# A change to a kernel

A Trainium2 kernel in raw Bass. Each change is traced through the code before it is run; then its result is given, and at the end why.

## The inputs

From the reference program:

~~~python
kernel_name = 'mk_audio_tower_d2_tok_audfeat4096_r4_3700bc'
~~~

The reference program's inputs, by name, type and shape:

~~~text
x: float32 [16, 64, 2048]
L0_tok_conv_in_w: float32 [128, 64, 7]
L0_tok_dw_w: float32 [128, 1, 5]
L0_tok_dw_b: float32 [128]
L0_tok_pw_w: float32 [128, 128, 1]
L0_tok_gn1_w: float32 [128]
L0_tok_gn1_b: float32 [128]
L0_tok_gn2_w: float32 [128]
L0_tok_gn2_b: float32 [128]
L0_attn_Wq: float32 [4096, 1024]
L0_attn_Wk: float32 [1024, 1024]
L0_attn_Wv: float32 [1024, 1024]
L0_attn_Wo: float32 [1024, 4096]
L0_ffn_route_w: float32 [8, 1024]
L0_ffn_A: float32 [8, 16, 1024]
L0_ffn_Bw: float32 [8, 1024, 16]
L1_ffn_W: float32 [1024, 1024]
L1_ffn_b: float32 [1024]
L1_ffn_Wq: float32 [256, 1024]
L1_ffn_Wk: float32 [256, 1024]
L1_ffn_A: float32 [8, 16, 1024]
L1_ffn_Bm: float32 [8, 1024, 16]
~~~

## The kernel

This version passes the check below. Parts that the changes do not touch are left out, as marked.

~~~python
from contextlib import ExitStack
import concourse.bass as bass
from concourse import mybir
F32 = mybir.dt.float32
F32R = mybir.dt.float32r
I32 = mybir.dt.int32
ALU = mybir.AluOpType
ACT = mybir.ActivationFunctionType
AX = mybir.AxisListType
P = 128
NB = 16
C_IN = 64
T_IN = 2048
L = 1024
KT = L // P
BANK = 512
EPS = 1e-5
TAPS, PAD = 7, 3
PAIRS = (TAPS + 1) // 2
DW, DW_PAD = 5, 2
RSQRT_SEED = 0x5F3759DF
NEWTON = 3
RSQRT_LINKS = 3 + NEWTON * 3
class Links:
    def __init__(self, engine, sem, base):
        self.engine, self.sem, self.base, self.n = engine, sem, base, 0
    def __call__(self, ins):
# ... lines 28 to 37 stand in the diff
        link(e.scalar_tensor_tensor(out=y, in0=t, scalar=1.5, in1=y, op0=ALU.add, op1=ALU.mult))
def row(ap3, i):
    return ap3[:, bass.ds(i, 1), :].rearrange("p a n -> p (a n)")
def landing(nc, ctx, name, shape):
    with nc.sbuf_tensor(f"{name}_raw", shape, F32) as raw:
        pass
    return raw, ctx.enter_context(nc.sbuf_tensor(name, shape, F32R))
def early(i, n):
    return isinstance(i, int) and i < n
# ... lines 47 to 52 left out
def after(engine, sem, count):
    if not early(count, 1):
        engine.wait_ge(sem, count + 1)
# ... lines 56 to 70 left out
QB = NB // QUARTERS
QT = QB * P
TILES = 2 + HEADS
SCALE = float(D) ** -0.5
TILE_AT = (0, 2, 3, 4, 5, 1)
VALUES = TILES - 1
class WeightStage:
# ... lines 78 to 81 left out
    def load(self, sp, g, j):
        src = self.w_qkv[bass.ds(g, 1), TILE_AT[j], :, :].rearrange("a p n -> (a p) n")
        sp.dma_start(self.buffers[j % 2][:, :], src).then_inc(self.landed[j % 2], 16)
class QuarterRows:
    LINKS = 3 * QB + 1 + RSQRT_LINKS + 1
    UNITS = 2 * QB
    def __init__(self, nc, ctx, h, ident):
        def sb(n, shape, dt=F32):
            return ctx.enter_context(nc.sbuf_tensor(f"qr_{n}", shape, dt))
        def sem(n):
            return ctx.enter_context(nc.semaphore(f"qr_{n}"))
# ... lines 93 to 96 left out
        self.st, self.mv = sb("st", [P, QB, 2, 6]), sb("mv", [P, QB, 2])
        self.var, self.tmp, self.root, self.rstd, self.shift = (
            sb(n, [P, QB]) for n in ("var", "tmp", "root", "rstd", "shift"))
# ... lines 100 to 103 left out
        self.hi_done, self.lo_done = sem("xhi_done"), sem("xlo_done")
        prime(nc, [self.norm, self.normed, self.turned, self.hi_done, self.lo_done])
    def stats(self, dve, qt, link, b):
        for c in range(2):
            link(dve.bn_stats(self.st[:, b, c, :], row(self.h, qt * QB + b)[:, c * BANK:(c + 1) * BANK]))
    def coefficients(self, dve, link):
        for b in range(QB):
            dve.memset(self.dummy[:, :], 0.0)
            link(dve.bn_aggr(self.mv[:, b, :], self.st[:, b, :, :]))
        link(dve.tensor_scalar(self.var[:, :], self.mv[:, :, 1], EPS, None, ALU.add))
        rsqrt(dve, self.root[:, :], self.var[:, :], self.tmp[:, :], link)
    def keep(self, dve, link, rstd, shift):
        dve.tensor_scalar(rstd, self.root[:, :], 1.0, None, ALU.mult)
        link(dve.scalar_tensor_tensor(out=shift, in0=self.mv[:, :, 0], scalar=-1.0, in1=self.root[:, :],
                                      op0=ALU.mult, op1=ALU.mult))
        assert link.n == self.LINKS
    def normalize(self, act, qt, b):
        after(act, self.norm, (qt + 1) * self.LINKS)
        if b >= 2:
# ... lines 123 to 134 stand in the diff
                                        self.ident[:, :])
                last.then_inc(self.turned, 1)
    def high(self, act, qt, banks, b):
        for c in range(2):
            after(act, self.turned, qt * self.UNITS + 2 * b + c + 1)
            act.copy(self.x_hi[:, c * KT // 2:(c + 1) * KT // 2, b * P:(b + 1) * P],
                     banks[:, c, :].rearrange("p (k t) -> p k t", t=P)).then_inc(self.hi_done, 1)
    def low(self, dve, qt, banks, b):
        for c in range(2):
            after(dve, self.hi_done, qt * self.UNITS + 2 * b + c + 1)
            tiles, cols = slice(c * KT // 2, (c + 1) * KT // 2), slice(b * P, (b + 1) * P)
            dve.tensor_tensor(self.x_lo[:, tiles, cols], banks[:, c, :].rearrange("p (k t) -> p k t", t=P),
                              self.x_hi[:, tiles, cols].bitcast(F32), ALU.subtract).then_inc(self.lo_done, 1)
def conv_stage(nc, h, ident, ones_mean, x, conv_w, dw_w, chan, pw_wT, rows, w_stage):
    XW = T_IN + 2 * PAD + 2
    XE = XW // 2
    T2 = T_IN // 2
# ... lines 152 to 157 stand in the diff
        def sem(name):
            return ctx.enter_context(nc.semaphore(name))
        x_in = [sb(f"cv_x{i}", [P, XW]) for i in range(2)]
        x_hi = [sb(f"cv_xhi{i}", [P, XE], F32R) for i in range(2)]
        x_lo = [sb(f"cv_xlo{i}", [P, XE], F32R) for i in range(2)]
        raw = [sb(f"cv_raw{i}", [P, 2, T2]) for i in range(2)]
        g = sb("cv_g", [P, 2, GW])
        tap_0 = sb("cv_tap0", [P, T2])
        y = [sb(f"cv_y{i}", [P, T2]) for i in range(2)]
        cw_hi = sb("cv_whi", [P, 2 * PAIRS * P], F32R)
        cw, cw_lo = landing(nc, ctx, "cv_wlo", [P, 2 * PAIRS * P])
        pw = sb("cv_pw", [P, P])
# ... lines 170 to 176 stand in the diff
        cp = ctx.enter_context(nc.psum_tensor("cv_cp", [P, NCH, BANK], F32))
        pp = ctx.enter_context(nc.psum_tensor("cv_pp", [P, 2, BANK], F32))
        sp = ctx.enter_context(nc.psum_tensor("cv_sp", [P, BANK], F32))
        cw_loaded, rest_loaded, pads = sem("cv_cw_loaded"), sem("cv_rest_loaded"), sem("cv_pads")
        w_hi_done, w_lo_done = sem("cv_whi_d"), sem("cv_wlo_d")
# ... lines 182 to 188 stand in the diff
        gelu1, tap_done, dw_acc = sem("cv_gelu1"), sem("cv_tap_done"), sem("cv_dw_acc")
        pw_done, gelu2 = sem("cv_pw_done"), sem("cv_gelu2")
        HEAD_LINKS = 2
# ... lines 192 to 208 stand in the diff
        with nc.Block() as block:
            @block.sync
            def _(sp_):
                sp_.dma_start(cw[:, 0:PAIRS * P], conv_w).then_inc(cw_loaded, 16)
                sp_.dma_start(cw[C_IN:P, PAIRS * P:2 * PAIRS * P], conv_w[0:C_IN, :]).then_inc(cw_loaded, 16)
                sp_.dma_start(cw[0:C_IN, (PAIRS + 1) * P:2 * PAIRS * P],
# ... lines 215 to 217 left out
                def body(it, par, on):
                    if not on(0):
                        return
                    if early(it, 1):
                        sp_.wait_ge(pads, 1)
                    if not early(it, 2):
                        sp_.wait_ge(xlo_done, it - 1)
                    src = x[bass.ds(it, 1), :, :].rearrange("b c t -> (b c) t")
                    sp_.dma_start(x_in[par][0:C_IN, PAD:PAD + T_IN], src).then_inc(x_loaded[par], 16)
                    sp_.dma_start(x_in[par][C_IN:P, PAD - 1:PAD - 1 + T_IN], src).then_inc(x_loaded[par], 16)
                    if early(it, 1):
# ... lines 229 to 234 left out
            def _(pool):
# ... lines 236 to 240 left out
                def split_in(i, par):
                    pool.wait_ge(xhi_done, i + 1)
                    if not early(i, 2):
                        pool.wait_ge(conv_done, (i - 1) * NCH)
                    pool.tensor_tensor(x_lo[par][:, :], even(par), x_hi[par][:, :].bitcast(F32),
                                       ALU.subtract).then_inc(xlo_done, 1)
                def body(it, par, on):
# ... lines 248 to 254 stand in the diff
            @block.scalar
            def _(act):
                act.wait_ge(cw_loaded, 64)
                act.copy(cw_hi[:, :], cw[:, :]).then_inc(w_hi_done, 1)
                def split_in(i, par):
                    act.wait_ge(x_loaded[par], (i // 2 + 1) * 32)
                    if not early(i, 2):
                        act.wait_ge(conv_done, (i - 1) * NCH)
                    act.copy(x_hi[par][:, :], even(par)).then_inc(xhi_done, 1)
                def evacuate(it, par, r):
# ... lines 265 to 272 stand in the diff
                        split_in(0, 0)
# ... lines 274 to 282 stand in the diff
                        act.activation(row(h, it - 4), pp[:, :, :], ACT.Gelu,
                                       bias=shift[:, 1:2], scale=scale[:, 1:2]).then_inc(gelu2, 1)
                    if on(2):
                        if not early(it, 3):
                            act.wait_ge(dw_acc, (it - 2) * DW_LINKS)
                        act.activation(g[:, :, 1:1 + T2], raw[par][:, :, :], ACT.Gelu,
                                       bias=shift[:, 0:1], scale=scale[:, 0:1]).then_inc(gelu1, 1)
# ... lines 290 to 303 stand in the diff
                steps(act, body)
            @block.vector
# ... lines 306 to 322 stand in the diff
                    dve.wait_ge(mean_mm, 2 * it - 1)
                    dve.tensor_copy(mean[:, :], sp[:, 0:2])
                    link(dve.tensor_tensor(dev[:, :], mv[:, :, 0], sp[:, 0:2], ALU.subtract))
# ... lines 326 to 339 stand in the diff
                    dve.tensor_tensor(shift[:, :], gamma_beta[:, :, 1], tmp[:, :], ALU.subtract).then_inc(coef, 1)
                def taps(i, par, which):
                    link = Links(dve, dw_acc, i * DW_LINKS + which[0] - 1)
                    acc = y[par][:, :]
                    if which[0] == 1:
                        dve.wait_ge(tap_done, i + 1)
                        if not early(i, 2):
                            dve.wait_ge(pw_done, i - 1)
                    for k in which:
                        link(dve.scalar_tensor_tensor(out=acc, in0=g[:, k % 2, k // 2:k // 2 + T2],
                                                      scalar=dww[:, k:k + 1], in1=tap_0[:, :] if k == 1 else acc,
# ... lines 351 to 381 stand in the diff
            def _(pe):
                pe.wait_ge(w_lo_done, 1)
                def conv(i, par, c):
                    r, at = c // 2, c % 2 * BANK
                    if not early(i, 1):
                        pe.wait_ge(raw_done, (i - 1) * 2 + r + 1)
                    if c == 0:
                        pe.wait_ge(xhi_done, i + 1)
                    for s in range(PAIRS):
                        w = slice((r * PAIRS + s) * P, (r * PAIRS + s + 1) * P)
                        cols = slice(at + s, at + s + BANK)
                        pe.matmul(cp[:, c, :], cw_hi[:, w], x_hi[par][:, cols], start=(s == 0), stop=False)
                        pe.matmul(cp[:, c, :], cw_lo[:, w], x_hi[par][:, cols], start=False, stop=False)
                    if c == 0:
                        pe.wait_ge(xlo_done, i + 1)
                    for s in range(PAIRS):
                        w = slice((r * PAIRS + s) * P, (r * PAIRS + s + 1) * P)
                        cols = slice(at + s, at + s + BANK)
                        last = pe.matmul(cp[:, c, :], cw_hi[:, w], x_lo[par][:, cols], start=False,
                                         stop=(s == PAIRS - 1))
                    last.then_inc(conv_done, 1)
                def average(it, on, which):
                    if not (on(1) or on(3)):
# ... lines 405 to 413 stand in the diff
                        pe.wait_ge(chain, (it - 1) * CHAIN_LINKS + MIDDLE_LINKS)
                    src = mv[:, :, 0] if which == 0 else dev[:, :]
                    pe.matmul(sp[:, 0:2], ones_mean[:, :], src, start=True, stop=True).then_inc(mean_mm, 1)
                def pointwise(i, par):
                    pe.wait_ge(dw_acc, (i + 1) * DW_LINKS)
                    if not early(i, 1):
                        pe.wait_ge(gelu2, i)
                    for c in range(2):
                        cols = slice(c * BANK, (c + 1) * BANK)
                        last = pe.matmul(pp[:, c, :], pw[:, :], y[par][:, cols], start=True, stop=True)
                    last.then_inc(pw_done, 1)
                def body(it, par, on):
# ... lines 426 to 437 stand in the diff
                    if on(0):
                        conv(it, par, 3)
                    average(it, on, 1)
                steps(pe, body)
def attention_stage(nc, h, ident, w_o, rope, rows, w_stage, next_rstd, next_shift):
    ROPED = TILES - 1
    with ExitStack() as ctx:
        def sb(name, shape, dt=F32):
            return ctx.enter_context(nc.sbuf_tensor(name, shape, dt))
        def sem(name):
            return ctx.enter_context(nc.semaphore(name))
        def psum(name):
            return ctx.enter_context(nc.psum_tensor(name, [P, BANK], F32))
# ... lines 451 to 470 left out
        proj = ctx.enter_context(nc.psum_tensor("at_proj", [P, 2, BANK], F32))
# ... lines 472 to 474 left out
        out = ctx.enter_context(nc.psum_tensor("at_out", [P, 2, BANK], F32))
# ... lines 476 to 491 left out
        def steps(e, first, step):
            first()
            step(0, -1, 1, False, 2, False)
            def quarter(qt, more):
                with e.Fori(0, KV // 2 - 1) as pair:
                    step(qt, pair * 2, 0, True, 2, False)
                    step(qt, pair * 2 + 1, 1, True, 2, False)
# ... lines 499 to 501 left out
            with e.Fori(1, QUARTERS - 1) as qt:
# ... lines 503 to 508 left out
        def wrapped(g):
            return g % KV if isinstance(g, int) else g
# ... lines 511 to 525 left out
        def before_turn(g, nxt):
            return isinstance(g, int) and g == KV - 2 and nxt == 2
        assert TILES % 2 == 0 and HEADS % 2 == 0
        with nc.Block() as block:
# ... lines 530 to 532 left out
            def _(sp):
                def load_o(s, g, r):
                    src = w_o[bass.ds(wrapped(g), 1), r, :, :].rearrange("a p n -> (a p) n")
                    sp.dma_start(o_stage[r % 2][:, :], src).then_inc(o_staged[r % 2], 16)
# ... lines 537 to 557 left out
            def _(act):
                def split_w(s, j):
                    act.wait_ge(w_stage.landed[j % 2], (s * (TILES // 2) + j // 2 + 1) * 16)
                    if not (isinstance(s, int) and s == 0 and j < 2):
                        after(act, proj_done, tile_at(s, j) - 1)
                    act.copy(w_hi[j % 2][:, :], w_stage.buffers[j % 2][:, :]).then_inc(whi_done, 1)
                def split_o(s, r):
# ... lines 565 to 567 left out
                    act.copy(wo_hi[:, r, :], o_stage[r % 2][:, :]).then_inc(wohi_done, 1)
                def first():
                    split_w(0, 0)
                def soft(n, b):
                    after(act, ntop_done, n + 1)
                    after(act, pT_mm, n)
                    for r in range(HEADS):
                        last = act.activation(probs[:, r, :], sc[b % 2][:, r * P:(r + 1) * P], ACT.Exp,
                                              bias=ntop[:, r:r + 1], scale=SCALE, accum_out=total[:, r:r + 1])
                    last.then_inc(exp_done, 1)
                def pT_out(n):
                    after(act, pT_mm, n + 1)
                    after(act, ov_mm, n)
                    act.copy(pT_hi[:, :], tp[:, :]).then_inc(phi_done, 1)
                def o_split(n):
                    after(act, ov_mm, n + 1)
                    after(act, out_mm, n)
                    act.copy(o_hi[:, :], ov[:, :]).then_inc(ohi_done, 1)
                def v_out(s):
                    after(act, proj_done, tile_at(s, VALUES) + 1)
                    act.copy(vT[:, :], proj[:, VALUES % 2, :]).then_inc(vT_done, 1)
                def v_rows(s):
                    after(act, v_turned, s + 1)
                    act.copy(v_hi[:, :, :], tp[:, :].rearrange("p (b d) -> p b d", d=D)).then_inc(vhi_done, 1)
                def step(qt, g, par, att, nxt, turn):
# ... lines 593 to 604 left out
                    if turn:
                        rows.high(act, qt + 1, proj, 0)
                        soft(n, 0)
                        rows.normalize(act, qt + 1, 2)
                        rows.high(act, qt + 1, proj, 1)
                        pT_out(n)
                        soft(n + 1, 1)
                        rows.normalize(act, qt + 1, 3)
                        rows.high(act, qt + 1, proj, 2)
                        pT_out(n + 1)
                        rows.high(act, qt + 1, proj, 3)
# ... lines 616 to 652 left out
            def _(dve):
                def rope_out(s, par, j):
                    n = s * ROPED + j
                    src = proj[:, j % 2, :]
                    dst = kT[par][:, :] if j == 0 else qT[par][:, j - 1, :]
                    HD = D // 2
# ... lines 659 to 666 left out
                    low, high = slice(0, HD), slice(HD, P)
# ... lines 668 to 672 left out
                    dve.tensor_tensor(dst, dst, turned[:, :], ALU.add).then_inc(roped, 1)
                def top_of(n, b):
# ... lines 675 to 678 left out
                    dve.tensor_scalar(ntop[:, :], top[:, :], -SCALE, None, ALU.mult).then_inc(ntop_done, 1)
                def normalize(n):
                    after(dve, exp_done, n + 1)
                    dve.reciprocal(rtotal[:, :], total[:, :]).then_inc(rtotal_done, 1)
                    after(dve, rtotal_done, n + 1)
                    dve.tensor_tensor(probs[:, :, :], probs[:, :, :],
                                      rtotal[:, :].rearrange("p (r a) -> p r a", a=1).to_broadcast([P, HEADS, P]),
                                      ALU.mult).then_inc(probs_done, 1)
# ... lines 687 to 705 left out
                def add(qt, n, b, nxt):
# ... lines 707 to 709 left out
                    dve.tensor_tensor(hb, hb, part, ALU.add).then_inc(added, 1)
                def step(qt, g, par, att, nxt, turn):
# ... lines 712 to 720 left out
                    stats = turn_next or for_next_stage
# ... lines 722 to 810 left out
            def _(pe):
# ... lines 812 to 849 left out
                def outputs(s, n, b, nxt):
# ... lines 851 to 855 left out
                    banks = out_banks(b, nxt)
# ... lines 857 to 902 left out
class Rows:
    LINKS = 3 + RSQRT_LINKS + 1
    def __init__(self, nc, ctx, name, h, ident, split=True):
        def sb(n, shape, dt=F32):
            return ctx.enter_context(nc.sbuf_tensor(f"{name}_{n}", shape, dt))
        def sem(n):
            return ctx.enter_context(nc.semaphore(f"{name}_{n}"))
# ... lines 910 to 916 left out
        self.st = sb("st", [P, GROUP, 2, 6])
        self.mv = sb("mv", [P, GROUP, 2])
        self.var, self.tmp, self.root = (sb(n, [P, GROUP]) for n in ("var", "tmp", "root"))
        self.rstd, self.shift = sb("rstd", [P, GROUP]), sb("shift", [P, GROUP])
# ... lines 921 to 926 left out
        self.lo_done = sem("xlo_done")
        self.sems = [self.norm, self.normed, self.turned, self.hi_done, self.lo_done]
    def stats(self, dve, group, tiles):
        for i in tiles:
            hb = row(self.h, group * GROUP + i)
            for c in range(2):
                last = dve.bn_stats(self.st[:, i, c, :], hb[:, c * BANK:(c + 1) * BANK])
        if GROUP - 1 in tiles:
            self.coefficients(dve, group, last)
    def coefficients(self, dve, group, last):
        link = Links(dve, self.norm, group * self.LINKS + 1)
        link(last)
        dve.memset(self.dummy[:, :], 0.0)
        for i in range(GROUP):
            last = dve.bn_aggr(self.mv[:, i, :], self.st[:, i, :, :])
        link(last)
        link(dve.tensor_scalar(self.var[:, :], self.mv[:, :, 1], EPS, None, ALU.add))
        rsqrt(dve, self.root[:, :], self.var[:, :], self.tmp[:, :], link)
        after(dve, self.normed, group * GROUP)
        dve.tensor_copy(self.rstd[:, :], self.root[:, :])
        link(dve.scalar_tensor_tensor(out=self.shift[:, :], in0=self.mv[:, :, 0], scalar=-1.0,
                                      in1=self.root[:, :], op0=ALU.mult, op1=ALU.mult))
        assert link.n == self.LINKS
    def normalize(self, act, group, i):
        t = group * GROUP + i
        after(act, self.norm, (group + 1) * self.LINKS)
        after(act, self.turned, t)
        act.activation(self.xn[:, :], row(self.h, t), ACT.Identity,
                       bias=self.shift[:, i:i + 1], scale=self.rstd[:, i:i + 1]).then_inc(self.normed, 1)
    def turn(self, pe, t):
        after(pe, self.normed, t + 1)
        after(pe, self.lo_done, t)
        for k in range(KT):
            last = pe.transpose(self.tp[:, k // 4, (k % 4) * P:(k % 4 + 1) * P],
                                self.xn[:, k * P:(k + 1) * P], self.ident[:, :])
        last.then_inc(self.turned, 1)
    def high(self, act, t, par, used, count):
        after(act, self.turned, t + 1)
        after(act, used, count)
        act.copy(self.x_hi[par][:, :, :], self.tp[:, :, :].rearrange("p a (k t) -> p (a k) t", t=P))\
           .then_inc(self.hi_done, 1)
    def low(self, dve, t, par):
        after(dve, self.hi_done, t + 1)
        dve.tensor_tensor(self.x_lo[par][:, :, :], self.tp[:, :, :].rearrange("p a (k t) -> p (a k) t", t=P),
                          self.x_hi[par][:, :, :].bitcast(F32), ALU.subtract).then_inc(self.lo_done, 1)
# ... lines 972 to 982 left out
class RowsAhead(Rows):
# ... lines 984 to 986 left out
        last = slice(NB - GROUP, NB)
        self.rstd, self.shift = rstd[:, last], shift[:, last]
# ... lines 989 to 994 left out
    def normalize(self, act, group, i):
        t = group * GROUP + i
        if not early(group, NB // GROUP - 1):
            after(act, self.norm, self.LINKS)
        after(act, self.turned, t)
        act.activation(self.xn[:, :], row(self.h, t), ACT.Identity, bias=self.all_shift[:, bass.ds(t, 1)],
                       scale=self.all_rstd[:, bass.ds(t, 1)]).then_inc(self.normed, 1)
    def turn(self, pe, t):
        after(pe, self.normed, t + 1)
        after(pe, self.hi_done, t)
        for k in range(KT):
            last = pe.transpose(self.tp[:, k // 4, (k % 4) * P:(k % 4 + 1) * P],
                                self.xn[:, k * P:(k + 1) * P], self.ident[:, :])
        last.then_inc(self.turned, 1)
    def copy(self, act, t, par, used, count):
        after(act, self.turned, t + 1)
        after(act, used, count)
        act.copy(self.x[par][:, :, :], self.tp[:, :, :].rearrange("p a (k t) -> p (a k) t", t=P))\
           .then_inc(self.hi_done, 1)
class Weight:
    CHUNK = 1024
    def __init__(self, nc, ctx, name, src):
        self.name, self.src, self.n = name, src, src.shape[1]
        self.chunks = -(-self.n // self.CHUNK)
        self.raw, self.lo = landing(nc, ctx, f"{name}_lo", [P, self.n])
        self.landed = [ctx.enter_context(nc.semaphore(f"{name}_landed{c}")) for c in range(self.chunks)]
    def add_high(self, nc, ctx):
        self.hi = ctx.enter_context(nc.sbuf_tensor(f"{self.name}_hi", [P, self.n], F32R))
        self.hi_done = ctx.enter_context(nc.semaphore(f"{self.name}_hi_done"))
        self.lo_done = ctx.enter_context(nc.semaphore(f"{self.name}_lo_done"))
# ... lines 1025 to 1027 left out
    def load(self, sp):
        for c in range(self.chunks):
            sp.dma_start(self.raw[:, self.cols(c)], self.src[:, self.cols(c)]).then_inc(self.landed[c], 16)
    def high(self, act):
        for c in range(self.chunks):
            act.wait_ge(self.landed[c], 16)
            act.copy(self.hi[:, self.cols(c)], self.raw[:, self.cols(c)]).then_inc(self.hi_done, 1)
    def low(self, e, chunks=None):
        for c in range(self.chunks) if chunks is None else chunks:
            e.wait_ge(self.hi_done, c + 1)
            cols = self.cols(c)
            e.tensor_tensor(self.lo[:, cols], self.raw[:, cols], self.hi[:, cols].bitcast(F32), ALU.subtract)\
             .then_inc(self.lo_done, 1)
    def ready(self, pe):
        pe.wait_ge(self.lo_done, self.chunks)
# ... lines 1043 to 1046 left out
class ScreenTables:
    def __init__(self, nc, ctx, f_dram, c_dram):
# ... lines 1049 to 1052 left out
        def pair(ap, k):
            return ap[:, k:k + 2, :].rearrange("p k n -> p (k n)")
        self.chunks = [(self.f_hi[:, k, :], f_raw[:, k, :], f_dram[:, k * L:(k + 1) * L])
                       for k in range(KT // 2)]
        self.chunks += [(pair(self.c_hi, k), pair(c_raw, k), c_dram[:, k * HALF:(k + 2) * HALF])
                        for k in range(0, KT // 2, 2)]
    def load(self, sp):
        for _, raw, src in self.chunks:
            sp.dma_start(raw, src).then_inc(self.landed, 16)
    def round(self, pool):
        pool.wait_ge(self.landed, 16 * len(self.chunks))
        for hi, raw, _ in self.chunks:
            pool.tensor_copy(hi, raw).then_inc(self.rounded, 1)
class ScreenStats:
    LINKS = 3 + RSQRT_LINKS + 1
    def __init__(self, nc, ctx, h, rstd, shift):
        def sb(n, shape):
            return ctx.enter_context(nc.sbuf_tensor(f"ss_{n}", shape, F32))
        self.h, self.rstd, self.shift = h, rstd, shift
        self.st, self.mv = sb("st", [P, QB, 2, 6]), sb("mv", [P, NB, 2])
        self.var, self.tmp = sb("var", [P, QB]), sb("tmp", [P, QB])
        self.norm = ctx.enter_context(nc.semaphore("ss_norm"))
    def take(self, dve, qt, b):
# ... lines 1076 to 1079 left out
        link = Links(dve, self.norm, qt * self.LINKS)
        these = slice(qt * QB, (qt + 1) * QB)
        mv, rstd, var, tmp = self.mv[:, these, :], self.rstd[:, these], self.var[:, :], self.tmp[:, :]
# ... lines 1083 to 1088 left out
        link(dve.scalar_tensor_tensor(out=self.shift[:, these], in0=mv[:, :, 0], scalar=-1.0, in1=rstd,
                                      op0=ALU.mult, op1=ALU.mult))
        assert link.n == self.LINKS
def mixture_stage(nc, h, ident, a_route, bw, experts, tables, stats, rstd, shift):
    with ExitStack() as ctx:
        def sb(name, shape, dt=F32):
            return ctx.enter_context(nc.sbuf_tensor(name, shape, dt))
        def sem(name):
            return ctx.enter_context(nc.semaphore(name))
        ar = sb("mx_ar", [P, KT * ROUTED])
        b = sb("mx_b", [P, L])
        rows = RowsAhead(nc, ctx, "mx", h, ident, rstd, shift)
# ... lines 1101 to 1117 left out
        with nc.Block() as block:
# ... lines 1119 to 1128 left out
            def _(act):
# ... lines 1130 to 1133 left out
                def body(g, i, t, on):
# ... lines 1135 to 1141 left out
                    act.copy(wt_sb[i % 2][:, :], wt[:, 0:P]).then_inc(wt_done, 1)
                tile_steps(act, before, body, lambda: None)
            @block.vector
            def _(dve):
                def before():
                    dve.wait_ge(numbers_in, 16)
                def route_of(t):
# ... lines 1149 to 1160 left out
                    dve.tensor_tensor(wh[:, :].rearrange("p (e r) -> p e r", r=RANK),
                                      pj[:, 0:ER].rearrange("p (e r) -> p e r", r=RANK),
                                      weight[:, :].rearrange("p (e a) -> p e a", a=1).to_broadcast([P, EXPERTS, RANK]),
                                      ALU.mult).then_inc(wh_done, 1)
                def add(t):
                    after(dve, out_mm, t + 1)
                    hb = row(h, t)
                    dve.tensor_tensor(hb, hb, out[:, :, :].rearrange("p a n -> p (a n)"), ALU.add).then_inc(added, 1)
# ... lines 1169 to 1211 left out
def screen(nc, h, ident, tables, stats, flag, weights):
    with ExitStack() as ctx:
        def sb(name, shape, dt=F32):
            return ctx.enter_context(nc.sbuf_tensor(name, shape, dt))
        def sem(name):
            return ctx.enter_context(nc.semaphore(name))
# ... lines 1218 to 1221 left out
        squares = [sb(f"sc_sq{i}", [P, 2, BANK]) for i in range(2)]
        power = [sb(f"sc_pw{i}", [P, KT // 2, QT], F32R) for i in range(2)]
        mv, rstd, shift = stats.mv, stats.rstd, stats.shift
# ... lines 1225 to 1236 left out
        with nc.Block() as block:
# ... lines 1238 to 1277 left out
            def _(act):
                def rows(qt, b):
# ... lines 1280 to 1283 left out
                    act.activation(xn[t % 2][:, :], h[:, t, :], ACT.Identity,
                                   bias=shift[:, t:t + 1], scale=rstd[:, t:t + 1]).then_inc(normed, 1)
                def high(qt, b):
                    t = qt * QB + b
                    act.wait_ge(turned, t + 1)
                    if qt >= 2 and b == 0:
                        act.wait_ge(spectrum, (qt - 1) * FT)
                    act.copy(x_hi[qt % 2][:, :, b * P:(b + 1) * P],
                             tp[:, :, :].rearrange("p a (k t) -> p (a k) t", t=P)).then_inc(hi_done, 1)
                def square(qt, i):
                    n = qt * FT + i
                    act.wait_ge(spectrum, n + 1)
                    if n >= 2:
                        act.wait_ge(powered, n - 1)
                    act.activation(squares[n % 2][:, :, :], ri[:, n % 2, :, :], ACT.Square).then_inc(squared, 1)
# ... lines 1299 to 1318 left out
                def turn(qt, b):
                    t = qt * QB + b
                    pe.wait_ge(fold_done, t + 1)
                    if t:
                        pe.wait_ge(hi_done, t)
                    for k in range(KT):
                        part, cols = k // 4, slice(k % 4 * P, (k % 4 + 1) * P)
                        last = pe.transpose(tp[:, part, cols], folded[t % 2][:, part, cols], ident[:, :])
                    last.then_inc(turned, 1)
# ... lines 1328 to 1368 left out
def delay_average(nc, ctx, h, ident, f_dram, g_dram, lags, rstd, shift):
    def sb(name, shape, dt=F32):
        return ctx.enter_context(nc.sbuf_tensor(name, shape, dt))
    fwd, inv = sb("da_fwd", [P, KT, L]), sb("da_inv", [P, KT, L])
    lag_row = sb("da_lags", [P, L])
    xn, corr, spread, one = (sb(f"da_{n}", [P, L]) for n in ("xn", "corr", "spread", "one"))
# ... lines 1375 to 1383 left out
    cleared = ctx.enter_context(nc.semaphore("da_cleared"))
    done = ctx.enter_context(nc.semaphore("da_done"))
    prime(nc, [done])
    S = len(TURNS)
    flat = power[:, :, :].rearrange("p k n -> p (k n)")
    def turn(e, t, name, ins):
        after(e, done, t * S + TURNS.index(name))
        ins().then_inc(done, 1)
# ... lines 1392 to 1395 left out
    def scalar(act):
        act.wait_ge(cleared, 1)
        with act.Fori(0, NB) as t:
            turn(act, t, "xn", lambda: act.activation(
                xn[:, :], row(h, t), ACT.Identity,
                bias=shift[:, bass.ds(t, 1)], scale=rstd[:, bass.ds(t, 1)]))
# ... lines 1402 to 1473 left out
def delay_stage(nc, h, ident, f_dram, g_dram, lags, rstd, shift, flag):
    with ExitStack() as ctx:
        def sb(name, shape, dt=F32):
            return ctx.enter_context(nc.sbuf_tensor(name, shape, dt))
# ... lines 1478 to 1481 left out
        with nc.Block() as block:
# ... lines 1483 to 1503 left out
            def _(act):
                with act.If(only_zero(act) < 1):
                    scalar(act)
                with act.Else():
                    act.wait_ge(gained, 1)
                    for t in range(ACT_TILES):
                        act.activation(h[:, t, :], h[:, t, :], ACT.Identity,
                                       bias=shift[:, t:t + 1], scale=gain[:, t:t + 1])
# ... lines 1512 to 1514 left out
def final_stage(nc, h, ident, w_t, qka, bm, bias, out_dram):
    SC = float(DK) ** -0.5
    with ExitStack() as ctx:
        def sb(name, shape, dt=F32):
            return ctx.enter_context(nc.sbuf_tensor(name, shape, dt))
        def sem(name):
            return ctx.enter_context(nc.semaphore(name))
# ... lines 1522 to 1524 left out
        rows = Rows(nc, ctx, "fn", h, ident)
# ... lines 1526 to 1542 left out
        with nc.Block() as block:
# ... lines 1544 to 1560 left out
            def _(act):
# ... lines 1562 to 1568 left out
                def body(g, i, t, on):
# ... lines 1570 to 1575 left out
                    act.activation(s8[:, :], s8[:, :], ACT.Exp, bias=col["ntop"][:, :], scale=SC,
                                   accum_out=col["total"][:, :]).then_inc(exp_done, 1)
# ... lines 1578 to 1583 left out
            def _(dve):
# ... lines 1585 to 1607 left out
                def add(t, par):
# ... lines 1609 to 1664 left out
def audio_tower(nc, x, conv_w, dw_w, chan, pw_t, w_qkv, w_o, rope, a_route, bw, experts, dft_fwd, dft_inv,
                lag_cos, lags, w_t, qka_t, bm_t, bias, out):
    with ExitStack() as ctx:
# ... lines 1668 to 1671 left out
        rstd, shift = (ctx.enter_context(nc.sbuf_tensor(n, [P, NB], F32)) for n in ("rstd", "shift"))
# ... lines 1673 to 1679 left out
def middle_stages(nc, h, ident, rstd, shift, mixture, delay, final, out):
    dft_fwd, dft_inv, lag_cos, lags = delay
    w_t, qka_t, bm_t, bias = final
    with ExitStack() as ctx:
        flag = ctx.enter_context(nc.sbuf_tensor("dl_flag", [1, 1], I32))
        qka, bm = Weight(nc, ctx, "fn_qka", qka_t), Weight(nc, ctx, "fn_bm", bm_t)
        with ExitStack() as inner:
            tables = ScreenTables(nc, inner, dft_fwd, lag_cos)
            stats = ScreenStats(nc, inner, h, rstd, shift)
# ... lines 1689 to 1692 left out
def _layout(a):
# ... lines 1694 to 1703 left out
    taps = np.zeros((P, C_IN, 2 * PAIRS), np.float32)
# ... lines 1705 to 1710 left out
    turn = np.sin(angle)
# ... lines 1712 to 1755 left out
~~~

## The check

Each version is built for the chip and then run in the instruction-level simulator with its race detector on. The run must end, and the outputs must be finite and agree with the reference within bounds. A version can fail by a data race, a semaphore race, a deadlock, NaN or inf, wrong values, a read of memory that it has not written, or a refusal by the build. The simulator fills memory that was never written with NaN and refuses most reads of bytes that still belong to an earlier tile.

## Change 1, to the kernel above

~~~diff
--- before.py
+++ after.py
@@ -28,10 +28,12 @@
         self.n += 1
         ins.then_inc(self.sem, 1)
         self.engine.wait_ge(self.sem, self.base + self.n)
-def rsqrt(e, y, v, t, link):
+def rsqrt(e, y, v, t, link, meanwhile=None):
     link(e.tensor_scalar(t.bitcast(I32), v.bitcast(I32), 1, None, ALU.logical_shift_right))
     link(e.tensor_scalar(y.bitcast(I32), t.bitcast(I32), -1.0, float(RSQRT_SEED), ALU.mult, ALU.add))
     link(e.tensor_scalar(v, v, -0.5, None, ALU.mult))
+    if meanwhile:
+        meanwhile()
     for _ in range(NEWTON):
         link(e.tensor_tensor(t, y, y, ALU.mult))
         link(e.tensor_tensor(t, t, v, ALU.mult))
@@ -123,12 +125,12 @@
             after(act, self.turned, qt * self.UNITS + 2 * b - 2)
         act.activation(self.xn[b % 2][:, :], row(self.h, qt * QB + b), ACT.Identity,
                        bias=self.shift[:, b:b + 1], scale=self.rstd[:, b:b + 1]).then_inc(self.normed, 1)
-    def turn(self, pe, qt, banks, *batches):
+    def turn(self, pe, qt, banks, *batches, sets=1):
         for b in batches:
             after(pe, self.normed, qt * QB + b + 1)
             for c in range(2):
-                if b > 0:
-                    after(pe, self.lo_done, qt * self.UNITS + 2 * b + c - 1)
+                if b >= sets:
+                    after(pe, self.lo_done, qt * self.UNITS + 2 * (b - sets) + c + 1)
                 for k in range(KT // 2):
                     at = (c * KT // 2 + k) * P
                     last = pe.transpose(banks[:, c, k * P:(k + 1) * P], self.xn[b % 2][:, at:at + P],
@@ -152,6 +154,7 @@
     GW = T2 + 2
     NCH = T_IN // BANK
     LAST = NB + 4
+    ROWS_FROM = 10
     with ExitStack() as ctx:
         def sb(name, shape, dt=F32):
             return ctx.enter_context(nc.sbuf_tensor(name, shape, dt))
@@ -170,7 +173,9 @@
         dww = sb("cv_dww", [P, DW])
         ch = sb("cv_ch", [P, 5])
         dummy = sb("cv_dummy", [P, 1])
-        st = [sb(f"cv_st{n}", [P, 4, 6]) for n in range(2)]
+        st = sb("cv_st", [P, 2, 6])
+        sums, spread = sb("cv_sums", [P, 2]), sb("cv_spread", [P, 1])
+        squares = sb("cv_squares", [P, 2, T2])
         mv = sb("cv_mv", [P, 2, 2])
         mean, dev, var, tmp, rstd, scale, shift = (
             sb(f"cv_{n}", [P, 2]) for n in ("mean", "dev", "var", "tmp", "rstd", "scale", "shift"))
@@ -182,7 +187,8 @@
         x_loaded = [sem(f"cv_x_loaded{i}") for i in range(2)]
         xhi_done, xlo_done = sem("cv_xhi_done"), sem("cv_xlo_done")
         conv_done, raw_done = sem("cv_conv_done"), sem("cv_raw_done")
-        head_done = [sem(f"cv_head_done{n}") for n in range(2)]
+        mean_known, spread_known, moments_in = sem("cv_mean_known"), sem("cv_spread_known"), sem("cv_moments_in")
+        head_done, cleared = sem("cv_head_done"), sem("cv_cleared")
         chain = sem("cv_chain")
         mean_mm = sem("cv_mean_mm")
         coef = sem("cv_coef")
@@ -192,17 +198,19 @@
         MIDDLE_LINKS = 3
         CHAIN_LINKS = MIDDLE_LINKS + 1 + RSQRT_LINKS + 2
         DW_LINKS = DW - 1
-        def from_end(it):
-            return LAST - it if isinstance(it, int) else 0
+        def at_step(it, n):
+            return isinstance(it, int) and it == n
+        def rows_banks(b):
+            return cp[:, b % 2 * 2:b % 2 * 2 + 2, :]
         def steps(e, body):
             def peeled(it):
                 body(it, it % 2, lambda k: 0 <= it - k < NB)
             for it in range(4):
                 peeled(it)
-            with e.Fori(2, NB // 2 - 1) as pair:
+            with e.Fori(2, ROWS_FROM // 2) as pair:
                 body(pair * 2, 0, lambda k: True)
                 body(pair * 2 + 1, 1, lambda k: True)
-            for it in range(NB - 2, LAST):
+            for it in range(ROWS_FROM, LAST):
                 peeled(it)
         def even(i):
             return x_in[i][:, :].rearrange("p (v s) -> p v s", s=2)[:, :, 0]
@@ -248,7 +256,9 @@
                     if early(it, 1):
                         split_in(0, 0)
                     if on(-1):
-                        if not early(it, 2):
+                        if on(3):
+                            pool.wait_ge(dw_acc, (it - 2) * DW_LINKS)
+                        elif not early(it, 2):
                             pool.wait_ge(coef, it - 1)
                         split_in(it + 1, 1 - par)
                 steps(pool, body)
@@ -265,8 +275,12 @@
                     act.wait_ge(conv_done, it * NCH + 2 * r + 2)
                     if r == 0 and not early(it, 2):
                         act.wait_ge(gelu1, it - 1)
-                    act.copy(raw[par][:, r, :], cp[:, 2 * r:2 * r + 2, :].rearrange("p a n -> p (a n)"))\
-                       .then_inc(raw_done, 1)
+                    act.activation(raw[par][:, r, :], cp[:, 2 * r:2 * r + 2, :].rearrange("p a n -> p (a n)"),
+                                   ACT.Identity, accum_out=sums[:, r:r + 1]).then_inc(raw_done, 1)
+                def square(i, par):
+                    act.wait_ge(mean_known, i + 1)
+                    act.activation(squares[:, :, :], raw[par][:, :, :], ACT.Square, bias=mv[:, 0, 0:1], scale=-1.0,
+                                   accum_out=spread[:, :]).then_inc(spread_known, 1)
                 def body(it, par, on):
                     if early(it, 1):
                         act.wait_ge(pads, 1)
@@ -274,9 +288,8 @@
                         act.wait_ge(rest_loaded, 48)
                     if on(-1):
                         split_in(it + 1, 1 - par)
-                    if from_end(it) == 1:
-                        rows.high(act, 0, cp, 0)
-                        rows.normalize(act, 0, 2)
+                    if on(1):
+                        square(it - 1, 1 - par)
                     if on(2) or on(4):
                         act.wait_ge(coef, it - 1)
                     if on(4):
@@ -290,14 +303,17 @@
                         act.wait_ge(gelu1, it - 1)
                         act.activation(tap_0[:, :], g[:, 0, 0:T2], ACT.Identity,
                                        bias=ch[:, 0:1], scale=dww[:, 0:1]).then_inc(tap_done, 1)
-                    if from_end(it) == 2:
+                    if at_step(it, NB - 1):
                         rows.normalize(act, 0, 0)
                         rows.normalize(act, 0, 1)
-                    if from_end(it) == 1:
-                        rows.high(act, 0, cp, 1)
+                    elif at_step(it, NB):
+                        rows.high(act, 0, rows_banks(0), 0)
+                        rows.normalize(act, 0, 2)
+                        rows.high(act, 0, rows_banks(1), 1)
                         rows.normalize(act, 0, 3)
-                        rows.high(act, 0, cp, 2)
-                        rows.high(act, 0, cp, 3)
+                    elif at_step(it, NB + 1):
+                        rows.high(act, 0, rows_banks(2), 2)
+                        rows.high(act, 0, rows_banks(3), 3)
                     if on(0):
                         evacuate(it, par, 0)
                         evacuate(it, par, 1)
@@ -306,17 +322,24 @@
             def _(dve):
                 dve.wait_ge(w_hi_done, 1)
                 dve.tensor_tensor(cw_lo[:, :], cw[:, :], cw_hi[:, :].bitcast(F32), ALU.subtract).then_inc(w_lo_done, 1)
-                dve.memset(mv[:, :, :], 0.0)
+                dve.memset(mv[:, :, :], 0.0).then_inc(cleared, 1)
+                dve.wait_ge(cleared, 1)
                 dve.wait_ge(rest_loaded, 48)
-                def head(n, i, chunks):
-                    link = Links(dve, head_done[n], i * HEAD_LINKS)
-                    for c, src in enumerate(chunks):
-                        if n == 0 and c % 2 == 0:
-                            dve.wait_ge(raw_done, i * 2 + c // 2 + 1)
-                        last = dve.bn_stats(st[n][:, c, :], src)
+                def mean_of(i):
+                    dve.wait_ge(raw_done, i * 2 + 2)
+                    dve.tensor_scalar(mv[:, 0, 0:1], sums[:, 0:1], sums[:, 1:2], 1.0 / T_IN, ALU.add, ALU.mult)\
+                       .then_inc(mean_known, 1)
+                def spread_of(i):
+                    dve.wait_ge(spread_known, i + 1)
+                    dve.tensor_scalar(mv[:, 0, 1:2], spread[:, :], 1.0 / T_IN, None, ALU.mult).then_inc(moments_in, 1)
+                def head(i):
+                    link = Links(dve, head_done, i * HEAD_LINKS)
+                    dve.wait_ge(pw_done, i + 1)
+                    for c in range(2):
+                        last = dve.bn_stats(st[:, c, :], pp[:, c, :])
                     link(last)
                     dve.memset(dummy[:, :], 0.0)
-                    link(dve.bn_aggr(mv[:, n, :], st[n][:, 0:len(chunks), :]))
+                    link(dve.bn_aggr(mv[:, 1, :], st[:, :, :]))
                     assert link.n == HEAD_LINKS
                 def middle(it):
                     link = Links(dve, chain, (it - 1) * CHAIN_LINKS)
@@ -326,14 +349,14 @@
                     link(dve.tensor_tensor(dev[:, :], dev[:, :], dev[:, :], ALU.mult))
                     link(dve.tensor_tensor(dev[:, :], dev[:, :], mv[:, :, 1], ALU.add))
                     assert link.n == MIDDLE_LINKS
-                def tail(it):
+                def tail(it, meanwhile):
                     link = Links(dve, chain, (it - 1) * CHAIN_LINKS + MIDDLE_LINKS)
                     gamma_beta = ch[:, 1:5].rearrange("p (n c) -> p n c", c=2)
                     dve.wait_ge(mean_mm, 2 * it)
                     if not early(it, 4):
                         dve.wait_ge(gelu2, it - 3 if not isinstance(it, int) else min(it - 3, NB))
                     link(dve.tensor_scalar(var[:, :], sp[:, 0:2], EPS, None, ALU.add))
-                    rsqrt(dve, rstd[:, :], var[:, :], tmp[:, :], link)
+                    rsqrt(dve, rstd[:, :], var[:, :], tmp[:, :], link, meanwhile)
                     link(dve.tensor_tensor(scale[:, :], gamma_beta[:, :, 0], rstd[:, :], ALU.mult))
                     link(dve.tensor_tensor(tmp[:, :], mean[:, :], scale[:, :], ALU.mult))
                     assert link.n == CHAIN_LINKS - MIDDLE_LINKS
@@ -351,31 +374,34 @@
                                                       op0=ALU.mult, op1=ALU.add))
                 def body(it, par, on):
                     if not early(it, 2):
-                        tail(it - 1)
+                        tail(it - 1, (lambda: mean_of(it - 1)) if on(1) else None)
+                    elif on(1):
+                        mean_of(it - 1)
+                    if on(3) and not at_step(it, NB + 2):
+                        taps(it - 3, 1 - par, (3, 4))
                     if on(1):
-                        head(0, it - 1, [raw[1 - par][:, c // 2, c % 2 * BANK:(c % 2 + 1) * BANK] for c in range(NCH)])
+                        spread_of(it - 1)
+                    if at_step(it, ROWS_FROM):
+                        dve.wait_ge(gelu2, QB)
+                    if early(it, NB - 2) and it >= ROWS_FROM:
+                        rows.stats(dve, 0, rows_link, it - ROWS_FROM)
+                    if at_step(it, NB - 2):
+                        rows.coefficients(dve, rows_link)
+                        rows.keep(dve, rows_link, rows.rstd[:, :], rows.shift[:, :])
                     if on(3):
-                        dve.wait_ge(pw_done, it - 2)
-                        head(1, it - 3, [pp[:, c, :] for c in range(2)])
+                        head(it - 3)
                     if on(2):
-                        taps(it - 2, par, (1, 2))
-                    if from_end(it) == 4:
-                        dve.wait_ge(gelu2, QB)
-                        rows.stats(dve, 0, rows_link, 0)
-                        rows.stats(dve, 0, rows_link, 1)
+                        taps(it - 2, par, (1,))
                     if on(1) or on(3):
                         middle(it)
                     if on(2):
-                        taps(it - 2, par, (3, 4))
-                    if from_end(it) == 3:
-                        rows.stats(dve, 0, rows_link, 2)
-                        rows.stats(dve, 0, rows_link, 3)
-                    if from_end(it) == 2:
-                        rows.coefficients(dve, rows_link)
-                        rows.keep(dve, rows_link, rows.rstd[:, :], rows.shift[:, :])
-                    if from_end(it) == 1:
-                        for b in range(QB):
-                            rows.low(dve, 0, cp, b)
+                        taps(it - 2, par, (2, 3, 4) if at_step(it, NB + 1) else (2,))
+                    if at_step(it, NB):
+                        rows.low(dve, 0, rows_banks(0), 0)
+                        rows.low(dve, 0, rows_banks(1), 1)
+                    elif at_step(it, NB + 1):
+                        rows.low(dve, 0, rows_banks(2), 2)
+                        rows.low(dve, 0, rows_banks(3), 3)
                 rows_link = Links(dve, rows.norm, 1)
                 steps(dve, body)
             @block.tensor
@@ -405,9 +431,9 @@
                         return
                     if which == 0:
                         if on(1):
-                            pe.wait_ge(head_done[0], it * HEAD_LINKS)
+                            pe.wait_ge(moments_in, it)
                         if on(3):
-                            pe.wait_ge(head_done[1], (it - 2) * HEAD_LINKS)
+                            pe.wait_ge(head_done, (it - 2) * HEAD_LINKS)
                         if not early(it, 2):
                             pe.wait_ge(chain, (it - 1) * CHAIN_LINKS)
                     else:
@@ -426,12 +452,15 @@
                     if on(0):
                         conv(it, par, 0)
                         conv(it, par, 1)
+                    if at_step(it, NB):
+                        pe.wait_ge(raw_done, NB * 2)
+                        for b in range(2):
+                            rows.turn(pe, 0, rows_banks(b), b, sets=2)
                     if on(3):
                         pointwise(it - 3, 1 - par)
-                    if from_end(it) == 1:
-                        pe.wait_ge(raw_done, NB * 2)
-                        for b in range(QB):
-                            rows.turn(pe, 0, cp, b)
+                    if at_step(it, NB + 1):
+                        for b in range(2, 4):
+                            rows.turn(pe, 0, rows_banks(b), b, sets=2)
                     if on(0):
                         conv(it, par, 2)
                     average(it, on, 0)
~~~

### Trace

1. Hunks in order.
- `rsqrt` gains `meanwhile`, called after its third link.
- `turn` gains `sets`; its lo_done wait now starts at batch `sets`.
- `ROWS_FROM = 10`.
- One `st`; new `sums`, `spread`, and `squares` (8192 B per partition).
- New semaphores mean_known, spread_known, moments_in, cleared; one head_done.
- `steps` peels from it=10; `rows_banks(b)` picks cp banks 0-1 or 2-3.
- Pool waits on dw_acc instead of coef where `on(3)`.
- Scalar: evacuation sums into `sums`, new `square`, row work moved to steps 15, 16, 17.
- Vector: mean_of, spread_of, a one-input head, taps split over two steps, row work at 10-14, 16 and 17.
- Tensor: new average waits, turns at 16 and 17.

2. Loop bounds. The old `Fori(2, NB // 2 - 1)` was followed by a peel from 14, so the end is exclusive. `Fori(2, 5)` covers it 4..9 and the peel resumes at 10. For symbolic `it`, `at_step` is False and `early(it, NB - 2)` is False, so `it >= ROWS_FROM` is never evaluated on an expression. For it 4..9 every `on(k)` used is really true.

3. Arithmetic. `mean_of` forms (sums0 + sums1) * 1/2048 with one pointer scalar and one immediate, a legal mix. `square` gives (mean - x)^2, since the Trainium skill's page on activation LUTs states func(scale*in + bias). Its sum over [2, 1024] divided by 2048 is the population variance. `accum_out` must overwrite rather than add to old content: attention uses `accum_out=total[:, r:r+1]` for every softmax, and no clear of `total` is printed in `soft`, which fits overwriting.

4. Is `sums` overwritten too early? evacuate(it) writes it; mean_of(it) reads after `raw_done, i * 2 + 2`. At step it+1, Scalar runs square(it), which waits `mean_known, i + 1`, before evacuate(it+1). Ordered. At it=16 square(15) runs and no evacuation follows.

5. `spread`, `squares` and `raw`. square(i) reads raw that Scalar itself wrote, but mean_known i+1 follows raw_done 2i+2, so the same-engine read is fenced. spread_of(i) waits spread_known i+1. The next square waits for mean_known i+2, issued by Vector after spread_of(i) with linked operations between. raw[par] is rewritten at step i+2, after the coef chain that began with spread_known, and after the gelu1 wait. No gap.

6. Are all bytes of `mv` written and ordered? The memset precedes mean_of(0) through `cleared`. Column 1 stays zero until head(0) at it=3, so the first average reads zeros, not unwritten bytes. average(1,0) waits moments_in >= 1; that increment follows spread_known, which follows mean_known, so both writes are covered. The later mean_of(it-1) sits in tail(it-1), after `mean_mm, 2 * it` for the earlier step, so Tensor has finished reading `mv[:, :, 0]`. The previous square has finished through spread_of. middle's same-engine read follows mean_mm, which depends on moments_in and head_done. For it=17,18 only head_done is awaited; the stale instance-0 moments are finite and unused.

7. Link counts. CHAIN_LINKS is untouched because mean_of increments mean_known only. HEAD_LINKS = 2: bn_stats and bn_aggr. Taps for item i use base 4i for (1,), 4i+1 for (2,), 4i+2 for (3,4); item 15 at it=17 uses (1,), then (2,3,4), and it=18 skips. Each item reaches 4(i+1). Parity: item it-3 lives in y[1-par], as passed.

8. Can `g` or tap_0 be overwritten before the delayed taps 3 and 4? gelu1 at step it waits `dw_acc, (it - 2) * DW_LINKS`, covering all items up to it-3, which Vector does in body it before spread_of. The wait closes it. Those taps need only tail(it-1) and evacuate(it-1), both earlier, so that wait can be met.

9. A middle trip for deadlock, it=6. Vector: tail(5) needs mean_mm 10 and gelu2 2; mean_of(5) needs raw_done 12, from Scalar step 5. taps(3,(3,4)) reaches dw_acc 16. Scalar: square(5) needs mean_known 6, then coef 5, gelu2 to 3, gelu1(4) after dw_acc 16. Vector: spread_of(5), then head(3) needs pw_done 4. Tensor: conv 0 and 1, pointwise(3) needs dw_acc 16 and gelu2 3, both available. taps(4,(1,)) needs tap_done 5; middle(6) needs mean_mm 11, whose average needs moments_in 6, head_done 8 and chain of 5. Pool's split_in(7) needs dw_acc 16. No cycle. First trip: it=1 takes the `elif on(1)` branch, mean_of(0), before square(0)'s wait.

10. Could tail overwrite scale or shift under Scalar? tail(it-1) waits gelu2 it-4, the last one issued at step it-1. gelu1 of that step is covered because taps(it-3,(1,)) in the previous body waited tap_done. Holds.

11. Row statistics. Steps 10..13 take tiles 0..3 after gelu2 >= 4, step 14 the coefficients: 8 + 4 + 1 + 12 + 1 = 26, and `3 * QB + 1 + RSQRT_LINKS + 1` is 26, so the assert holds. Scalar normalizes tiles 0 and 1 at step 15 with norm complete.

12. Turns at it=16. Tensor waits raw_done 32, so cp is fully evacuated, then writes banks 0-1 (batch 0) and 2-3 (batch 1). Only normed 2 is needed, from step 15. Scalar step 16: high 0, normalize 2 after turned 2 frees xn[0], high 1, normalize 3 after turned 4. Vector low 0 and 1 follow hi_done. Each bank passes Tensor, Scalar, Vector through semaphores, so the bank-collision rule on the Trainium skill's PSUM page is respected.

13. it=17. pointwise(14) needs dw_acc 60 and gelu2 14, both reached before Scalar's high 2. Turns of batches 2 and 3 wait lo_done 1..4 in order (`2 * (b - sets) + c + 1`), given by Vector in body 16. average(17,0) then follows; middle(17) and taps(15,(2,3,4)) precede low 2 and 3. The last trips: tail(17) and tail(18) run without `meanwhile`, pointwise(15) gets dw_acc 64, and head(15) gets pw_done 16. Row totals for attention stay 8. With sets=1, the wait is 2b+c-1, as before.

14. Space and names. Printed conv buffers come to about 86.7 KB with squares, h 64 KiB, row buffers about 40 KiB, weight stage about 8 KiB if [P, 1024]: near 203,000 of about 212,800 bytes. Some allocations are left out, so this is not exact, but the margin exceeds 5 KiB. PSUM is unchanged. Unseen uses of `from_end` cannot be checked; every printed one is replaced.

15. Weighing. No fault was met. The riskiest new access is the write of `mv[:, 0, 0:1]` inside tail, against Tensor's and Scalar's earlier reads; `dve.wait_ge(mean_mm, 2 * it)` and the spread_known wait close it. The remaining doubt is unseen space. The forecast is a pass.

Verdict before the run: it passes the check (chance of passing: 87 in 100).

### Result

The version passed the check.

## Why change 1 passed

A near version failed with a data race:

~~~text
RaceCondition: Single-core race (core 0)
WRITE(cv_mv) without proper synchronization with prior op WRITE(cv_mv) which is DVE instruction #2, but this WRITE is only synchronized with DVE instructions through #1.
Prior Instruction I-521 : DVE Memset out=[dt.float32@cv_mv_set:[[4, 128], [1, 4]]] mode=Const constant=0 
[cut]
~~~

From that version to this one:

~~~diff
--- before.py
+++ after.py
@@ -189,5 +189,5 @@
         conv_done, raw_done = sem("cv_conv_done"), sem("cv_raw_done")
         mean_known, spread_known, moments_in = sem("cv_mean_known"), sem("cv_spread_known"), sem("cv_moments_in")
-        head_done = sem("cv_head_done")
+        head_done, cleared = sem("cv_head_done"), sem("cv_cleared")
         chain = sem("cv_chain")
         mean_mm = sem("cv_mean_mm")
@@ -323,5 +323,6 @@
                 dve.wait_ge(w_hi_done, 1)
                 dve.tensor_tensor(cw_lo[:, :], cw[:, :], cw_hi[:, :].bitcast(F32), ALU.subtract).then_inc(w_lo_done, 1)
-                dve.memset(mv[:, :, :], 0.0)
+                dve.memset(mv[:, :, :], 0.0).then_inc(cleared, 1)
+                dve.wait_ge(cleared, 1)
                 dve.wait_ge(rest_loaded, 48)
                 def mean_of(i):
~~~

The easiest place to break is the first `mean_of(0)`. It writes `mv[:, 0, 0:1]`, and `dve.memset(mv[:, :, :], 0.0)` wrote the same bytes earlier on the same engine. Its own wait, `raw_done, i * 2 + 2`, concerns Scalar's evacuations. That chain reaches back through the convolution to `w_lo_done`, the Vector instruction before the memset.

The near version had a bare memset. Its message says that a write of `cv_mv` is ordered only through DVE #1, while the memset is #2. #1 is likely the `cw_lo` subtraction. The later writer is cut from the message; it is likely `mean_of(0)`, the first write to `mv` after the memset. The two added lines, `.then_inc(cleared, 1)` and `dve.wait_ge(cleared, 1)`, supply the missing order.

In the kernel before the change the bare memset was safe: `mv` was next written by `bn_aggr`, after `link(last)` had waited for a later Vector instruction. Moving instance 0 to `mean_of` removed that link.

The rule comes from the message: queue order on Vector does not order two writes. The Trainium skill's VectorE page says that DRAIN does not make a same-engine read-after-write safe. The near version's effect on a chip is not run.

The trace in hindsight. Step 6 decided it: it closes the memset against `mean_of(0)` "through `cleared`", the very pair of lines that the near version lacks. Step 15 ranks the later calls of the same write, those inside `tail`, as riskiest, against Tensor's and Scalar's earlier reads, which `mean_mm` and `spread_known` do order.

The recounts agree: 26 row links, dw_acc 60 and 64, mean_mm 10 and 11. The printed convolution buffers come to 86,848 bytes per partition, close to step 14's 86.7 KB, which leaves out 176 bytes of small buffers.

Step 14 rested partly on left-out allocations for the row buffers and weight stage; the build settles that doubt. Step 3 inferred from `total` that `accum_out` overwrites; the pass fits that in the simulator and settles nothing about the chip.

To carry over. When a statistic moves from a chain of linked Vector operations to a single write that waits only on another engine, check what now orders that write after the initial memset of the same buffer on Vector.
